# A change to a kernel

A Trainium2 kernel in raw Bass. Each change is traced through the code before it is run; then its result is given, and at the end why.

## The inputs

From the reference program:

~~~python
kernel_name = 'mk_decoder_preln_d2_seqx_r4_310a38'
~~~

The reference program's inputs, by name, type and shape:

~~~text
x: float32 [2, 1024, 256]
ctx_1024: float32 [2, 154, 256]
mask_SxS2_bk0: bool [1024, 154]
L0_attn_norm_g: float32 [256]
L0_attn_norm_b: float32 [256]
L0_attn_qw: float32 [256, 256]
L0_attn_kw: float32 [256, 256]
L0_attn_vw: float32 [256, 256]
L0_attn_ow: float32 [256, 256]
L0_attn_ob: float32 [256]
L0_attn_ffn_norm_g: float32 [256]
L0_attn_ffn_norm_b: float32 [256]
L0_attn_w1: float32 [512, 256]
L0_attn_b1: float32 [512]
L0_attn_w2: float32 [256, 512]
L0_attn_b2: float32 [256]
L0_xattn_w_q: float32 [256, 256]
L0_xattn_w_k: float32 [256, 256]
L0_xattn_w_v: float32 [256, 256]
L0_xattn_w_o: float32 [256, 256]
L0_ffn_rhs: float32 [256, 256]
L1_attn_Wq: float32 [256, 256]
L1_attn_Wk: float32 [256, 256]
L1_attn_Wv: float32 [256, 512]
L1_attn_Wg: float32 [256, 512]
L1_attn_gk_w1: float32 [256, 16]
L1_attn_gk_w2: float32 [16, 256]
L1_attn_gk_b: float32 [256]
L1_attn_Wo: float32 [512, 256]
L1_attn_rms_w: float32 [128]
L1_xattn_wq: float32 [256, 256]
L1_xattn_wk: float32 [256, 256]
L1_xattn_wv: float32 [256, 256]
L1_xattn_wo: float32 [256, 256]
L1_ffn_w1: float32 [1024, 256]
L1_ffn_conv_w: float32 [1024, 1, 3]
L1_ffn_conv_b: float32 [1024]
L1_ffn_w2: float32 [256, 1024]
~~~

## The kernel

This version passes the check below. Parts that the changes do not touch are left out, as marked.

~~~python
from contextlib import ExitStack
import math
import numpy as np
import concourse.bass as bass
from concourse import mybir
F32 = mybir.dt.float32
BF16 = mybir.dt.bfloat16
U8 = mybir.dt.uint8
ALU = mybir.AluOpType
ACT = mybir.ActivationFunctionType
AXX = mybir.AxisListType.X
P = 128
B, T, D = 2, 1024, 256
N = B * T
NT = N // P
BLK = 512
NB = N // BLK
SUB = BLK // P
KD = D // P
H, DH = 16, 16
NP = H // 2
CTX = 154
PAIR = 2 * CTX
MT = (103, 103, 102)
F1 = 2 * D
GH, GK, GV = 4, 64, 128
LR = 16
FH = 1024
NC = FH // P
# ... lines 30 to 35 stand in the diff
FIRST_DMAS = 16 * len(FIRST)
EARLY = ("group_mean", "ob", "gn1", "vw", "qw", "kw", "ow", "col_parity", "decay", "k_decay", "q_decay", "chunk_decay", "same_head",
         "b2", "gn2", "w1", "b1", "w2")
ONE = 1
def gammas():
    g = np.exp(np.linspace(math.log(1 / 32), math.log(1 / 512), H).astype(np.float32)).astype(np.float32)
    return (np.float32(1.0) - g).astype(np.float64)
def constants():
# ... lines 44 to 53 left out
    dm = np.zeros((P, 4, 2, 2, P))
    for grp in range(4):
        for kk in range(2):
            for par in range(2):
                h = 8 * kk + 2 * grp + par
                dm[:, grp, kk, par] = np.where(n >= m, g[h] ** np.maximum(n - m, 0), 0) / math.sqrt(DH)
    c["decay"] = dm.reshape(P, -1)
    c["k_decay"] = g[dim_head][None, :] ** (P - 1 - p)[:, None]
    qd = np.stack([g[dim_head[kk * P:(kk + 1) * P]][:, None] ** (p + 1)[None, :] for kk in range(2)], 1)
# ... lines 63 to 65 left out
    c["keep"] = np.broadcast_to(np.array([[0.0, 1.0] * B]), (P, NB))
# ... lines 67 to 69 left out
    v_mask, den = np.zeros((P, 3, P)), np.zeros((P, 3, 32))
    sel = np.zeros((4, 32, PAIR))
    at = 0
    for j, w in enumerate(MT):
        par = (at + np.arange(w)) // CTX
        v_mask[:w, j] = par[:, None] == (np.arange(P) // DH % 2)[None, :]
        den[:w, j] = par[:, None] == (np.arange(32) // DH)[None, :]
        at += w
    for r in range(PAIR):
        sel[:, r // CTX, r] = -1
        sel[:, 2 + r // CTX, r] = -1
    c["v_mask"] = v_mask.reshape(P, -1)
    c["den_rows"] = den.reshape(P, -1)
    c["halo_keep"] = np.broadcast_to(np.array([[0., 1., 1., 0., 0., 1., 1., 0.]]), (P, 2 * NB))
# ... lines 84 to 87 left out
class Chain:
    def __init__(self, eng, sem):
        self.eng, self.sem, self.base, self.n, self.off = eng, sem, 0, 0, 0
    def begin(self, i, per):
        self.per, self.n, self.off = per, 0, i * per
    def link(self, ins):
        self.n += 1
        ins.then_inc(self.sem, 1)
        self.eng.wait_ge(self.sem, self.off + (self.base + self.n) + ONE)
# ... lines 97 to 99 left out
        self.n, self.off = 0, 0
# ... lines 101 to 117 left out
        ins = nc.vector.tensor_scalar(
            xn[:, s * D:(s + 1) * D], R.x[:, tokens(i, s)],
            R.mv[:, bass.ds(i * (2 * SUB) + 2 * s, 1)], R.rstd[:, bass.ds(i * SUB + s, 1)],
            ALU.subtract, ALU.mult)
    ins.then_inc(last_sem, 1)
def turn(nc, ps, xn, ident, last_sem, bank0=0):
# ... lines 124 to 133 left out
        ins = nc.vector.bn_stats(R.st[:, 6 * s:6 * s + 6], R.x[:, tokens(i, s)])
# ... lines 135 to 137 left out
        ins = nc.vector.bn_aggr(R.st_mv[:, 2 * s:2 * s + 2], R.st[:, 6 * s:6 * s + 6])
    chain.link(ins)
    chain.link(nc.vector.tensor_scalar(R.mv[:, bass.ds(i * (2 * SUB), 2 * SUB)], R.st_mv[:, :], 1.0, None, ALU.mult))
def rstd_stage(nc, R, name, loaded=False):
    R.sem.next_stage()
    with ExitStack() as ctx:
# ... lines 144 to 148 left out
        def _(dve):
# ... lines 150 to 153 left out
            nc.vector.tensor_scalar(R.rv[:, :], R.mv[:, :].rearrange("p (t c) -> p t c", c=2)[:, :, 1],
                                    EPS, None, ALU.add).then_inc(own, 1)
# ... lines 156 to 199 left out
        def sb(n, w):
            return ctx.enter_context(nc.sbuf_tensor(f"{name}_{n}", [P, w], F32))
# ... lines 202 to 204 left out
        ps = ctx.enter_context(nc.psum_tensor(f"{name}_ps", [P, 512], F32))
# ... lines 206 to 243 left out
def to_channels_stage(nc, R, A):
    R.sem.next_stage()
    with ExitStack() as ctx:
# ... lines 247 to 249 left out
        xn = ctx.enter_context(nc.sbuf_tensor("ch_xn", [P, SUB * D], F32))
        ps = ctx.enter_context(nc.psum_tensor("ch_ps", [P, 2, 512], F32))
# ... lines 252 to 273 left out
        def _(pool):
            pool.wait_ge(R.s_c, FIRST_DMAS)
            with pool.Fori(0, NB) as i:
                pool.wait_ge(xn_ready, i + 1 + ONE)
                nc.gpsimd.tensor_tensor(
                    R.y[:, tokens(i, 0, SUB)].rearrange("p (s d) -> p s d", d=D),
                    xn[:, :].rearrange("p (s d) -> p s d", d=D),
                    R.t["ob"][:, :].unsqueeze(1).to_broadcast([P, SUB, D]), ALU.add).then_inc(y_saved, 1)
# ... lines 282 to 292 left out
        def _(act):
            with act.Fori(0, NB) as i:
                for k in range(KD):
                    act.wait_ge(turned, i * 2 + k + 1 + ONE)
                    nc.scalar.activation(R.xt[:, bass.ds(i * BLK + k * N, BLK)], ps[:, k, :], ACT.Copy).then_inc(xt_saved, 1)
# ... lines 298 to 301 left out
def retention_stage(nc, R):
    R.sem.next_stage()
    with ExitStack() as ctx:
        def sem(n):
            return (R.sem(f"ret_{n}"))
        def sb(n, w):
            return ctx.enter_context(nc.sbuf_tensor(f"ret_{n}", [P, w], F32))
# ... lines 309 to 321 left out
        ps = ctx.enter_context(nc.psum_tensor("ret_ps", [P, 8, 512], F32))
        KV, Y, O, U = 4, 5, 6, 7
# ... lines 324 to 338 left out
        def _(dve):
# ... lines 340 to 343 left out
            for st, s, i, c in schedule(dve):
# ... lines 345 to 384 left out
                elif st == "O":
                    dve.wait_ge(su_ready, c + 1 + ONE)
                    dve.wait_ge(state_ready, c + i + 1 + ONE)
                    nc.vector.tensor_tensor(
                        upd[:, :].rearrange("p (k n) -> p k n", k=KD), ps[:, U, 0:D].rearrange("p (k n) -> p k n", k=KD),
                        W["same_head"][:, :].unsqueeze(1).to_broadcast([P, KD, P]), ALU.mult).then_inc(upd_own, 1)
# ... lines 391 to 396 left out
                elif st == "Y":
# ... lines 398 to 402 left out
                    nc.vector.scalar_tensor_tensor(ynew[:, :], ps[:, Y, 0:D], rq[:, s:s + 1], R.y[:, tokens(i, s)],
                                                   ALU.mult, ALU.add).then_inc(y_made, 1)
# ... lines 405 to 411 left out
        def _(pool):
            pool.wait_ge(R.s_r, R.all_r)
            for st, s, i, c in schedule(pool):
# ... lines 415 to 422 left out
                elif st == "Y":
                    pool.wait_ge(y_made, c + 1 + ONE)
                    nc.gpsimd.tensor_tensor(R.y[:, tokens(i, s)], ynew[:, :], W["b2"][:, :], ALU.add).then_inc(y_kept, 1)
# ... lines 426 to 511 left out
        def _(act):
            for st, s, i, c in schedule(act):
                if st == "J":
# ... lines 515 to 522 left out
                    nc.scalar.activation(kt[:, :].rearrange("p (k n) -> p k n", k=KD), ps[:, 2:4, :], ACT.Copy).then_inc(kt_saved, 1)
# ... lines 524 to 535 left out
                elif st == "A":
                    act.wait_ge(o_ready, c + 1 + ONE)
                    act.wait_ge(y_ready, c + ONE)
                    nc.scalar.activation(ot[:, :], ps[:, O, 0:D], ACT.Copy).then_inc(o_saved, 1)
# ... lines 540 to 545 left out
def ffn_stage(nc, R):
    R.sem.next_stage()
    with ExitStack() as ctx:
        def sem(n):
            return (R.sem(f"ffn_{n}"))
        def sb(n, w):
            return ctx.enter_context(nc.sbuf_tensor(f"ffn_{n}", [P, w], F32))
        xg_ready, h_ready, act_ready, out_ready, xy_added, x_done, own, carrier = (
            sem(n) for n in "xg_ready h_ready act_ready out_ready xy_added x_done own carrier".split())
        HB = BLK // 2
        xg, hs = ([sb(f"{n}{h}", w) for h in range(2)] for n, w in (("xg", KD * HB), ("hs", 4 * HB)))
        ps = ctx.enter_context(nc.psum_tensor("ffn_ps", [P, 8, 512], F32))
# ... lines 558 to 560 left out
        before = lambda n: max(n - 1, 0) if isinstance(n, int) else n - 1
        def schedule(eng):
# ... lines 563 to 568 left out
            for st in ("H1", "V0", "V1"):
                yield st[0], int(st[1]), NB - 1, (NB - 1) * 2 + int(st[1])
        @block.vector
        def _(dve):
            chain = Chain(dve, own)
            for st, h, i, n in schedule(dve):
                if st == "G":
                    dve.wait_ge(h_ready, before(n) + ONE)
                    for k in range(KD):
                        ins = nc.vector.tensor_scalar(
                            xg[h][:, k * HB:(k + 1) * HB], R.xt[:, bass.ds(i * BLK + k * N + h * HB, HB)],
                            R.g_scale[:, bass.ds(i + k * 4, 1)], R.g_shift[:, bass.ds(i + k * 4, 1)], ALU.mult, ALU.add)
                    ins.then_inc(xg_ready, 1)
                elif st == "V":
                    dve.wait_ge(out_ready, n + 1 + ONE)
                    dve.wait_ge(xy_added, i + 1 + ONE)
                    nc.vector.tensor_tensor(R.x[:, tokens(i, 2 * h, 2)], ps[:, OUT + h, :], R.x[:, tokens(i, 2 * h, 2)], ALU.add).then_inc(x_done, 1)
                    if h == 1:
                        dve.wait_ge(x_done, i * 2 + 2 + ONE)
                        chain.begin(i, 3)
                        block_stats(nc, R, chain, carrier, i)
        @block.gpsimd
        def _(pool):
            with pool.Fori(0, NB) as i:
                pool.wait_ge(x_done, i * 2 + ONE)
                nc.gpsimd.tensor_tensor(R.x[:, tokens(i, 0, SUB)], R.x[:, tokens(i, 0, SUB)], R.y[:, tokens(i, 0, SUB)],
                                        ALU.add).then_inc(xy_added, 1)
# ... lines 596 to 616 left out
        def _(act):
            for st, h, i, n in schedule(act):
                if st == "H":
                    act.wait_ge(h_ready, n + 1 + ONE)
                    act.wait_ge(out_ready, before(n) + ONE)
                    for m in range(4):
                        ins = nc.scalar.activation(hs[h][:, m * HB:(m + 1) * HB], ps[:, 2 * h + m // 2, (m % 2) * HB:(m % 2 + 1) * HB],
                                                   ACT.Silu, bias=W["b1"][:, m:m + 1])
# ... lines 625 to 635 stand in the diff
        else:
# ... lines 637 to 645 stand in the diff
                if u + 2 < XA_UNITS:
                    yield "M", n, u + 2
            elif st == "W2":
                if u > 0:
                    yield "W", 2, u - 1
            elif st == "N":
                if u > 0:
                    yield "N", 0, u - 1
            elif st == "Q":
                if i + 1 < NB:
                    yield "Q", i + 1, u
            elif st in "xX":
                if i + 2 < NB:
                    yield st, i + 2, u
            elif st in "OS":
                if i > 0:
                    yield st, i - 1, u
            else:
                yield st[0], n, u
    yield "W", 2, XA_UNITS - 1
    for st in "NOS":
        yield st, NB - 1 if st != "N" else 0, XA_UNITS - 1
def xattn_stage(nc, R, layer):
    zero_mask = layer == 0
    L = f"xa{layer}_"
    R.sem.next_stage()
    with ExitStack() as ctx:
        def sem(n):
            return (R.sem(L + n))
# ... lines 675 to 685 stand in the diff
        qt = [sb(f"qt{n}", KD * BLK) for n in range(2)]
# ... lines 687 to 701 stand in the diff
        wq, wk, wv, wo = (W[f"x{layer}_{n}"] for n in ("wq", "wk", "wv", "wo"))
        block = ctx.enter_context(nc.Block())
        def penalty(u, n, g):
            if zero_mask:
                return pen[u % 3][:, (n * 2 + g) * PAIR:(n * 2 + g + 1) * PAIR]
# ... lines 707 to 717 stand in the diff
            else:
                uses = []
            for key, by in uses:
                slot[key] = len(reader)
                reader.append(by)
        def bank(st, n, u, h=0):
            return (0, 2, 6)[slot[st, n, u, h] % 3]
        def wait_free(pe, st, n, u, h=0):
            before = slot[st, n, u, h] - 3
            if before >= 0:
                signal, count = reader[before]
                pe.wait_ge(signal, count + ONE)
        @block.vector
# ... lines 731 to 750 stand in the diff
                    normalise(nc, R, dve, n, xn, xn_ready)
                elif st == "K":
                    dve.wait_ge(k_ready, 1 + ONE)
                    for b in range(B):
                        for k in range(KD):
                            ins = nc.vector.tensor_tensor(
                                kb[b][k][:, :].rearrange("p (a k) -> p a k", a=2),
                                ps[:, bank(st, n, u) + b, k * CTX:(k + 1) * CTX].unsqueeze(1).to_broadcast([P, 2, CTX]),
                                W["parity"][:, :].unsqueeze(2).to_broadcast([P, 2, CTX]), ALU.mult)
                    ins.then_inc(k_saved, 1)
                elif st == "V":
                    dve.wait_ge(v_ready, n + 1 + ONE)
                    for j in range(3):
                        ins = nc.vector.tensor_tensor(
                            vb[n][0:MT[j], j * D:(j + 1) * D].rearrange("p (k d) -> p k d", k=KD),
                            ps[0:MT[j], bank(st, n, u) + j // 2, (j % 2) * D:(j % 2 + 1) * D].rearrange("p (k d) -> p k d", k=KD),
# ... lines 767 to 804 stand in the diff
                        dve.wait_ge(out_ready, i - 1 + ONE)
                    nc.vector.tensor_tensor(ot[i % 2][:, kk * BLK:(kk + 1) * BLK], ps[:, NUM, :], rd[:, :], ALU.mult).then_inc(o_saved, 1)
                elif st == "O":
                    dve.wait_ge(out_ready, n + 1 + ONE)
                    out = bank(st, n, u)
                    nc.vector.tensor_tensor(
                        R.x[:, tokens(n, 0, SUB)].rearrange("p (b n) -> p b n", b=2), ps[:, out:out + 2, :],
                        R.x[:, tokens(n, 0, SUB)].rearrange("p (b n) -> p b n", b=2), ALU.add).then_inc(x_done, 1)
                elif st == "S":
                    dve.wait_ge(x_done, n + 1 + ONE)
                    tail.begin(n, 3)
                    block_stats(nc, R, tail, carrier, n)
        @block.gpsimd
        def _(pool):
            pool.wait_ge(opened, ONE)
            if not zero_mask:
                nc.gpsimd.tensor_copy(mf[:, :], W["mask"][:, :]).then_inc(mask_own, 1)
# ... lines 822 to 847 stand in the diff
                    pe.wait_ge(xn_ready, n + 1 + ONE)
                    wait_free(pe, st, n, u)
                    turn(nc, ps, xn, W["ident"][:, :], turned, bank(st, n, u))
                elif st == "Q":
                    pe.wait_ge(xt_saved, n + 1 + ONE)
                    wait_free(pe, st, n, u)
                    for q in range(KD):
                        for k in range(KD):
                            ins = nc.tensor.matmul(ps[:, bank(st, n, u) + q, :], wq[:, k * D + q * P:k * D + (q + 1) * P], xt[:, k * BLK:(k + 1) * BLK],
                                                   start=(k == 0), stop=(k == KD - 1))
                    ins.then_inc(q_ready, 1)
                elif st == "K":
                    wait_free(pe, st, n, u)
                    for b in range(B):
                        for q in range(KD):
                            for k in range(KD):
                                ins = nc.tensor.matmul(ps[:, bank(st, n, u) + b, q * CTX:(q + 1) * CTX], wk[:, k * D + q * P:k * D + (q + 1) * P],
                                                       W["ctx"][:, (b * KD + k) * PAIR:(b * KD + k) * PAIR + CTX], start=(k == 0), stop=(k == KD - 1))
                    ins.then_inc(k_ready, 1)
                elif st == "V":
                    wait_free(pe, st, n, u)
                    for j in range(3):
                        for k in range(KD):
                            at = (n * KD + k) * PAIR + ROW0[j]
                            ins = nc.tensor.matmul(ps[0:MT[j], bank(st, n, u) + j // 2, (j % 2) * D:(j % 2 + 1) * D], W["ctx"][:, at:at + MT[j]],
                                                   wv[:, k * D:(k + 1) * D], start=(k == 0), stop=(k == KD - 1))
                    ins.then_inc(v_ready, 1)
                elif st == "M":
                    pe.wait_ge(q_saved, i + 1 + ONE)
                    pe.wait_ge(k_saved, 1 + ONE)
                    for h in range(2):
                        wait_free(pe, st, n, u, h)
                        for g in range(2):
                            r = slice(32 * (2 * h + g), 32 * (2 * h + g) + 32)
                            ins = nc.tensor.matmul(ps[:, bank(st, n, u, h) + g, 0:PAIR], qt[i % 2][r, kk * BLK + n * P:kk * BLK + (n + 1) * P],
                                                   kb[b][kk][r, :], start=True, stop=True)
                        ins.then_inc(sc_ready, 1)
                elif st == "P":
                    pe.wait_ge(parts_ready, u + 1 + ONE)
                    wait_free(pe, st, n, u)
                    for s in range(SUB):
                        ins = nc.tensor.transpose(ps[:, bank(st, n, u), 0:256].bitcast(BF16)[:, s * P:(s + 1) * P], parts[:, s * P:(s + 1) * P], R.ident_b[:, :])
                    ins.then_inc(mt_ready, 1)
                elif st == "T":
# ... lines 892 to 894 left out
                    for g in range(4):
                        r = slice(32 * g, 32 * g + 32)
                        nc.tensor.matmul(ps[0:MT[n], bank(st, n, u, g // 2) + g % 2, :], kb[b][kk][r, rows_j], qt[i % 2][r, kk * BLK:(kk + 1) * BLK],
                                         start=True, stop=True)
                    pe.wait_ge(mt_saved, u + 1 + ONE)
                    for g in range(4):
                        r = slice(32 * g, 32 * g + 4)
                        nc.tensor.matmul(ps[0:MT[n], bank(st, n, u, g // 2) + g % 2, :], R.shift_rows[r, rows_j], mt[u % 2][r, :],
                                         start=False, stop=True, skip_group_check=True)
                    if zero_mask:
                        pe.wait_ge(zero_found, u * 8 + 8 + ONE)
                    else:
                        pe.wait_ge(mask_ready, 1 + ONE)
                    for g in range(4):
                        for s in range(SUB):
                            ins = nc.tensor.matmul(ps[0:MT[n], bank(st, n, u, g // 2) + g % 2, s * P:(s + 1) * P],
                                                   penalty(u, 2 * s + g // 2, g % 2)[:, rows_j], R.ident_b[:, :],
                                                   start=False, stop=True, skip_group_check=True)
                        if g % 2:
                            ins.then_inc(t_ready, 1)
                elif st == "W":
                    pe.wait_ge(e_ready, u * 6 + n * 2 + 2 + ONE)
                    pe.wait_ge(v_saved, B + ONE)
                    if n == 0:
                        pe.wait_ge(o_saved, u + ONE)
                    for part in range(2):
                        for g in range(4):
                            c = n * D + kk * P + 32 * g
# ... lines 923 to 926 left out
                elif st == "O":
                    pe.wait_ge(o_saved, n * 2 + 2 + ONE)
                    wait_free(pe, st, n, u)
                    for s in range(SUB):
                        for k in range(KD):
                            ins = nc.tensor.matmul(ps[:, bank(st, n, u) + s // 2, (s % 2) * D:(s % 2 + 1) * D], ot[n % 2][:, k * BLK + s * P:k * BLK + (s + 1) * P],
                                                   wo[:, k * D:(k + 1) * D], start=(k == 0), stop=(k == KD - 1))
                    ins.then_inc(out_ready, 1)
        @block.scalar
# ... lines 936 to 942 stand in the diff
                    act.wait_ge(turned, n + 1 + ONE)
                    act.wait_ge(q_ready, n + ONE)
                    nc.scalar.activation(xt[:, :].rearrange("p (k n) -> p k n", k=KD), ps[:, at:at + 2, :], ACT.Copy).then_inc(xt_saved, 1)
                elif st == "Q":
                    act.wait_ge(q_ready, n + 1 + ONE)
# ... lines 948 to 961 stand in the diff
                elif st == "T":
                    for h in range(2):
                        act.wait_ge(t_ready, u * 6 + n * 2 + h + 1 + ONE)
                        if u > 0:
                            act.wait_ge(w_done, (u - 1) * 3 + n + 1 + ONE)
                        at = bank(st, n, u, h)
                        nc.scalar.activation(w[n][0:MT[n], h * 2 * BLK:(h + 1) * 2 * BLK].rearrange("p (g n) -> p g n", g=2), ps[0:MT[n], at:at + 2, :],
                                             ACT.Exp).then_inc(e_ready, 1)
                elif st == "N":
# ... lines 971 to 977 stand in the diff
    R.sem.next_stage()
    with ExitStack() as ctx:
        def sem(n):
            return (R.sem(f"i8_{n}"))
        def sb(n, w, dt=F32):
            return ctx.enter_context(nc.sbuf_tensor(f"i8_{n}", [P, w], dt))
        (rs_ready, rs_row_ready, wq_ready, xq_ready, turned, xt_saved, out_ready, x_done, own, round_own, tail_own, carrier) = (
            sem(n) for n in "rs_ready rs_row_ready wq_ready xq_ready turned xt_saved out_ready x_done own round_own tail_own carrier".split())
        wmax, wrow, wf, wq = sb("wmax", KD), sb("wrow", D), sb("wf", KD * D), sb("wq", KD * D, BF16)
        winv = sb("winv", D)
        xn, am, ri, ls = sb("xn", SUB * D), sb("am", SUB), sb("ri", SUB), sb("ls", NT)
        xq, xt, sc = sb("xq", SUB * D, BF16), sb("xt", KD * BLK, BF16), sb("sc", SUB * D)
        ps = ctx.enter_context(nc.psum_tensor("i8_ps", [P, 8, 512], F32))
# ... lines 991 to 994 left out
        def _(dve):
            chain = Chain(dve, own)
            chain.begin(0, 9)
            chain.link(nc.vector.tensor_reduce(wmax[:, :], W["rhs_t"][:, :].rearrange("p (k n) -> p k n", k=KD), AXX, ALU.max,
# ... lines 999 to 1004 left out
            chain.link(nc.vector.tensor_tensor(wf[:, :].rearrange("p (k n) -> p k n", k=KD), W["rhs"][:, :].rearrange("p (k n) -> p k n", k=KD),
                                               winv[:, :].unsqueeze(1).to_broadcast([P, KD, D]), ALU.mult))
            chain.link(nc.vector.tensor_scalar(wf[:, :], wf[:, :], MAGIC, MAGIC, ALU.add, ALU.subtract))
# ... lines 1008 to 1013 left out
            def rounded(i):
                rounding.begin(i, 5)
                dve.wait_ge(xq_ready, i + ONE)
                for s in range(SUB):
                    ins = nc.vector.tensor_scalar(
                        xn[:, s * D:(s + 1) * D], R.x[:, tokens(i, s)],
                        R.mv[:, bass.ds(i * (2 * SUB) + 2 * s, 1)], R.rstd[:, bass.ds(i * SUB + s, 1)], ALU.subtract, ALU.mult)
                rounding.link(ins)
                rounding.link(nc.vector.tensor_reduce(am[:, :], xn[:, :].rearrange("p (s d) -> p s d", d=D), AXX, ALU.max,
# ... lines 1023 to 1027 left out
                for s in range(SUB):
                    ins = nc.vector.tensor_scalar(xn[:, s * D:(s + 1) * D], xn[:, s * D:(s + 1) * D], ri[:, s:s + 1], MAGIC, ALU.mult, ALU.add)
                rounding.link(ins)
                nc.vector.tensor_scalar(xq[:, :], xn[:, :], -MAGIC, None, ALU.add).then_inc(xq_ready, 1)
# ... lines 1032 to 1083 left out
def gla_stage(nc, R):
    R.sem.next_stage()
    with ExitStack() as ctx:
        def sem(n):
            return (R.sem(f"gla_{n}"))
        def sb(n, w, dt=F32):
            return ctx.enter_context(nc.sbuf_tensor(f"gla_{n}", [P, w], dt))
# ... lines 1091 to 1105 left out
        ps = ctx.enter_context(nc.psum_tensor("gla_ps", [P, 8, 512], F32))
# ... lines 1107 to 1130 left out
        def _(dve):
# ... lines 1132 to 1137 left out
            for st, s, i, c in schedule(dve):
# ... lines 1139 to 1142 left out
                elif st == "L":
# ... lines 1144 to 1146 left out
                    nc.vector.tensor_tensor(z[:, :].rearrange("p (s d) -> p s d", d=D), ps[:, 0:2, :].rearrange("p b (s d) -> p (b s) d", d=D),
                                            W["gk_b"][:, :].unsqueeze(1).to_broadcast([P, SUB, D]), ALU.add).then_inc(z_ready, 1)
                    dve.wait_ge(z_ready, i + 1 + ONE)
                    nc.vector.scalar_tensor_tensor(zn[:, :], z[:, :], -1.0, z[:, :], ALU.mult, ALU.min).then_inc(zneg_ready, 1)
                elif st == "N" and head_of(i):
                    dve.wait_ge(l_ready, i + 1 + ONE)
                    dve.wait_ge(kt_mm, i * SUB + ONE)
                    nc.vector.scalar_tensor_tensor(g[:, :], z[:, :], 0.0, zn[:, :], ALU.min, ALU.subtract).then_inc(g_ready, 1)
# ... lines 1155 to 1170 left out
                elif st == "M":
# ... lines 1172 to 1182 left out
                    nc.vector.scalar_tensor_tensor(a[:, :], ps[:, 4, :], 3e38, W["causal"][:, :], ALU.min, ALU.mult).then_inc(a_ready, 1)
# ... lines 1184 to 1201 left out
                elif st == "w":
                    dve.wait_ge(out_mm, i * 2 + s + 1 + ONE)
                    nc.vector.tensor_tensor(R.x[:, tokens(i, 2 * s, 2)], ps[:, out_bank(i, s), :], R.x[:, tokens(i, 2 * s, 2)], ALU.add).then_inc(x_done, 1)
# ... lines 1205 to 1209 left out
        def _(pool):
            with pool.Fori(0, NB) as i:
                pool.wait_ge(gate_e, i + 1 + ONE)
                nc.gpsimd.tensor_tensor(gate[:, :].rearrange("p (s n) -> p s n", s=SUB), gate[:, :].rearrange("p (s n) -> p s n", s=SUB),
                                        W["rms_w"][:, :].unsqueeze(1).to_broadcast([P, SUB, 512]), ALU.mult).then_inc(gate_ready, 1)
        @block.tensor
        def _(pe):
# ... lines 1217 to 1222 left out
            for st, s, i, c in schedule(pe):
# ... lines 1224 to 1299 left out
                elif st == "t":
# ... lines 1301 to 1304 left out
                    for t, bank in enumerate(turn_banks(i, s)):
                        for h in range(GH):
                            at = (2 * s + t) * 512 + h * P
# ... lines 1308 to 1319 left out
        def _(act):
            for st, s, i, c in schedule(act):
                b = s % 2
                if st == "X":
                    act.wait_ge(turned, i + 1 + ONE)
                    act.wait_ge(v_mm, i * SUB + ONE)
                    nc.scalar.activation(xt[:, :].rearrange("p (k n) -> p k n", k=KD), ps[:, 0:2, :], ACT.Copy).then_inc(xt_saved, 1)
                elif st == "1":
                    act.wait_ge(g1_mm, i + 1 + ONE)
                    act.wait_ge(gl_mm, i + ONE)
                    nc.scalar.activation(g1[0:LR, :], ps[0:LR, 2, :], ACT.Copy).then_inc(g1_saved, 1)
                elif st == "Q":
                    act.wait_ge(q_mm, i + 1 + ONE)
                    act.wait_ge(q1_ready, i * SUB + ONE)
                    nc.scalar.activation(qt[:, :].rearrange("p (k n) -> p k n", k=KD), ps[:, 4:6, :], ACT.Copy).then_inc(q_saved, 1)
# ... lines 1335 to 1337 left out
                elif st == "K":
                    act.wait_ge(k_mm, i + 1 + ONE)
                    nc.scalar.activation(kt[:, 0:BLK], ps[:, 2, :], ACT.Copy)
                    nc.scalar.activation(kt[:, BLK:2 * BLK], ps[:, 6, :], ACT.Copy).then_inc(k_saved, 1)
                elif st == "N":
                    if head_of(i):
                        act.wait_ge(e_ready, i + 1 + ONE)
                        nc.scalar.activation(zn[:, :], zn[:, :], ACT.Ln, bias=1.0).then_inc(l_ready, 1)
                    if tail_of(i):
                        act.wait_ge(sq_ready, i * SUB + ONE)
                        act.wait_ge(on_ready, i * 2 - 2 + ONE)
                        nc.scalar.activation(rr[:, :], ss[:, :], ACT.Ln, scale=1.0 / GV, bias=R.eps[:, 0:1]).then_inc(log_ready, 1)
# ... lines 1350 to 1356 left out
                elif st == "P":
# ... lines 1358 to 1372 left out
                    nc.scalar.activation(v[b][:, :], ps[:, 2, :], ACT.Copy).then_inc(v_saved, 1)
# ... lines 1374 to 1382 left out
                elif st == "t":
# ... lines 1384 to 1388 left out
                    nc.scalar.activation(turned_o(i, s)[:, 512:1024], ps[:, second, :], ACT.Copy).then_inc(ot_saved, 1)
BN_STEPS = "h0 h1 H0 h2 H1 h3 H2 h4 H3 h5 H4 h6 H5 H6 h7 H7 R0 R1 Q0 R2 Q1 R3 V0 Q2 V1 Q3 V2 V3".split()
def bitnet_stage(nc, R):
    R.sem.next_stage()
    with ExitStack() as ctx:
        def sem(n):
            return (R.sem(f"bn_{n}"))
        def sb(n, w, dt=F32):
            return ctx.enter_context(nc.sbuf_tensor(f"bn_{n}", [P, w], dt))
# ... lines 1398 to 1404 left out
        ps = ctx.enter_context(nc.psum_tensor("bn_ps", [P, 8, 512], F32))
        W = R.t
        ws, wm, winv = sb("ws", 2), sb("wm", 2), sb("winv", 2)
        def ternary(engine, eng, n, wq, signal, first):
# ... lines 1409 to 1411 left out
            engine.tensor_scalar(wf[:, :], wf[:, :], -1.0, MAGIC, ALU.max, ALU.add).then_inc(signal, 1)
            eng.wait_ge(signal, first + 2 + ONE)
            engine.tensor_scalar(wq[:, :], wf[:, :], -MAGIC, None, ALU.add).then_inc(signal, 1)
        with ExitStack() as ctx1:
            def sb1(n, w, dt=F32):
                return ctx1.enter_context(nc.sbuf_tensor(f"bn_{n}", [P, w], dt))
            junk = sb1("junk", KD * FH)
            xn, xq, am, sc, ri = sb1("xn", SUB * D), sb1("xq", SUB * D, BF16), sb1("am", SUB), sb1("sc", SUB), sb1("ri", SUB)
            with nc.Block() as block:
                @block.vector
                def _(dve):
                    chain = Chain(dve, xn_own)
                    with dve.Fori(0, NB) as i:
# ... lines 1425 to 1440 left out
                        nc.vector.tensor_scalar(xq[:, :], xn[:, :], -MAGIC, None, ALU.add).then_inc(xq_ready, 1)
# ... lines 1442 to 1468 left out
                def _(act):
                    nc.scalar.activation(junk[:, :], W["bw1"][:, :], ACT.Abs, accum_out=ws[:, 0:1]).then_inc(sums_own, 1)
                    act.wait_ge(sums_own, 1 + ONE)
                    nc.scalar.activation(junk[:, :], W["bw2"][:, :], ACT.Abs, accum_out=ws[:, 1:2]).then_inc(sums_ready, 1)
                    with act.Fori(0, NB) as i:
# ... lines 1474 to 1477 left out
                        nc.scalar.activation(srow[:, bass.ds(i * BLK + 1, BLK)], ps[:, 2, :], ACT.Copy).then_inc(xt_saved, 1)
# ... lines 1479 to 1484 left out
        with nc.Block() as block:
# ... lines 1486 to 1494 left out
            def _(dve):
                for st, c, i, n, used in schedule(dve):
# ... lines 1497 to 1506 left out
                    elif st == "H":
                        dve.wait_ge(t0_ready, n + 1 + ONE)
                        dve.wait_ge(hs_ready, n + 1 + ONE)
                        nc.vector.scalar_tensor_tensor(t0[b][:, :], hs[b][:, 1:BLK + 1], W["conv_w"][:, 3 * c + 1:3 * c + 2], t0[b][:, :],
                                                       ALU.mult, ALU.add).then_inc(tap_ready, 1)
# ... lines 1512 to 1514 left out
                        nc.vector.scalar_tensor_tensor(f[:, c * BLK:(c + 1) * BLK], hs[b][:, 2:BLK + 2], W["conv_w"][:, 3 * c + 2:3 * c + 3], t0[b][:, :],
                                                       ALU.mult, ALU.add).then_inc(conv_ready, 1)
                    elif st == "R":
# ... lines 1518 to 1528 left out
                        nc.vector.tensor_scalar(hh[b][:, :].rearrange("p (b n) -> p b n", b=2), tr, ri2[:, c:c + 1], MAGIC,
                                                ALU.mult, ALU.add).then_inc(r_ready, 1)
                    elif st == "V":
                        dve.wait_ge(out_mm, n + 1 + ONE)
                        nc.vector.scalar_tensor_tensor(R.x[:, tokens(i, c)], ps[:, OUT, 0:D], os[:, c:c + 1], R.x[:, tokens(i, c)],
                                                       ALU.mult, ALU.add).then_inc(x_done, 1)
# ... lines 1535 to 1574 left out
            def _(act):
                for st, c, i, n, used in schedule(act):
# ... lines 1577 to 1580 left out
                    if st == "h":
                        act.wait_ge(hs_ready, n + 1 + ONE)
                        act.wait_ge(conv_ready, used + ONE)
                        nc.scalar.activation(t0[b][:, :], hs[b][:, 0:BLK], ACT.Identity, scale=W["conv_w"][:, 3 * c:3 * c + 1],
                                             bias=W["conv_b"][:, c:c + 1]).then_inc(t0_ready, 1)
# ... lines 1586 to 1588 left out
                    elif st == "R":
                        act.wait_ge(r_ready, n + 1 + ONE)
                        act.wait_ge(qt_mm, used + ONE)
                        nc.scalar.activation(hq[b][:, :], hh[b][:, :], ACT.Copy, bias=-MAGIC).then_inc(q_ready, 1)
                    elif st == "Q":
                        act.wait_ge(qt_mm, n + 1 + ONE)
                        act.wait_ge(out_mm, used + ONE)
                        nc.scalar.activation(hqt[b][:, :], ps[:, QT, :].bitcast(BF16), ACT.Copy).then_inc(qt_saved, 1)
# ... lines 1597 to 1606 left out
def program(nc, A, out, stages=99, only=None):
    R = Space()
    with ExitStack() as ctx:
        def sb(n, w, dt=F32):
            return ctx.enter_context(nc.sbuf_tensor(n, [P, w], dt))
        R.x, R.mv, R.rv, R.rstd = sb("x_res", NT * D), sb("mv", 2 * NT), sb("rv", NT), sb("rstd", NT)
        R.st, R.st_mv = sb("st", 6 * SUB), sb("st_mv", 2 * SUB)
        R.order = [n for n in A if n not in ("x", "shift_rows")]
        early = ctx.enter_context(ExitStack())
        R.t = {n: sb(f"w_{n}", A[n].shape[1], A[n].dtype) for n in R.order if n not in EARLY}
        R.eps, R.tiny = R.t["eps"], R.t["tiny"]
        R.ident_b, R.shift_rows = sb("ident_b", P, BF16), sb("shift_rows_b", PAIR, BF16)
        R.t.update({n: early.enter_context(nc.sbuf_tensor(f"w_{n}", [P, A[n].shape[1]], A[n].dtype)) for n in EARLY})
        R.sem = Semaphores(nc)
        R.s_x = [ctx.enter_context(nc.semaphore(f"x{b}_loaded")) for b in range(B)]
        R.s_c, R.s_r, R.s_w = (ctx.enter_context(nc.semaphore(n)) for n in ("first_loaded", "layer0_loaded", "weights_loaded"))
        R.second = [n for n in R.order if n in SECOND]
        R.third = [n for n in R.order if n not in FIRST and n not in SECOND]
        R.all_r, R.all_w = 16 * len(R.second), 16 * len(R.third)
# ... lines 1626 to 1658 left out
def layout(inp):
# ... lines 1660 to 1678 left out
    mask = n["mask_SxS2_bk0"].reshape(T // P, P, CTX).transpose(1, 0, 2).reshape(P, -1)
# ... lines 1680 to 1702 left out
~~~

## The check

Each version is built for the chip and then run in the instruction-level simulator with its race detector on. The run must end, and the outputs must be finite and agree with the reference within bounds. A version can fail by a data race, a semaphore race, a deadlock, NaN or inf, wrong values, a read of memory that it has not written, or a refusal by the build. The simulator fills memory that was never written with NaN and refuses most reads of bytes that still belong to an earlier tile.

## Change 1, to the kernel above

~~~diff
--- before.py
+++ after.py
@@ -30,6 +30,7 @@
 EPS = 1e-5
 MAGIC = 12582912.0
 BIG = 1e30
+LOWER, UPPER = 1.0 - 2.0 ** -13, 1.0 + 2.0 ** -13
 FIRST = ("shift_rows", "ident", "group_mean", "ob", "gn1")
 SECOND = ("vw", "qw", "kw", "ow", "parity", "col_parity", "decay", "k_decay", "q_decay", "chunk_decay", "same_head", "keep",
           "b2", "gn2", "w1", "b1", "w2")
@@ -625,11 +626,11 @@
                     ins.then_inc(act_ready, 1)
 ROW0 = (0, MT[0], MT[0] + MT[1])
 XA_UNITS = NB * KD
-XA_FIRST = "x K X Q M0 M1 M2 M3 V0 P V1 m0 x1 X1".split()
-XA_EVEN = "T0 M1 W2 M2 N Q M3 W0 T1 m0 W1 P x T2".split()
-XA_ODD = "T0 M1 W2 M2 N O X M3 W0 T1 m0 W1 P T2 S".split()
-def xattn_schedule():
-    for st in XA_FIRST:
+XA_FIRST = ("x K X Q x1 M0 M1 M2 V0 M3 p X1 P m0 V1".split(), "x X K Q x1 V0 M0 M1 X1 M2 M3 p V1 P m0".split())
+XA_UNIT = (("M1 W2 N x T0 M2 Q T1 M3 W0 T2 p m0 W1 P".split(), "X M1 W2 T0 M2 N O S T1 M3 W0 p T2 m0 W1 P".split()),
+           ("W2 N T0 M1 T1 M2 Q M3 W0 T2 x W1 p P m0".split(), "W2 N T0 M1 X M2 O T1 S W0 T2 M3 W1 p m0 P".split()))
+def xattn_schedule(layer):
+    for st in XA_FIRST[layer]:
         n = int(st[1:] or 0)
         if st[0] == "m":
             yield "M", n, 1
@@ -637,9 +638,9 @@
             yield st[0], n, 0
     for u in range(XA_UNITS):
         i, kk = u // KD, u % KD
-        for st in XA_ODD if kk else XA_EVEN:
+        for st in XA_UNIT[layer][kk]:
             n = int(st[1:] or 0)
-            if st[0] in "MP":
+            if st[0] in "MPp":
                 if u + 1 < XA_UNITS:
                     yield st[0], n, u + 1
             elif st[0] == "m":
@@ -675,11 +676,11 @@
         def sb(n, w, dt=F32):
             return ctx.enter_context(nc.sbuf_tensor(L + n, [P, w], dt))
         (xn_ready, turned, xt_saved, q_ready, q_saved, k_ready, k_saved, v_ready, v_saved,
-         sc_ready, sc_copied, zero_found, sc_made, max_made, parts_ready, mt_ready, mt_saved, t_ready,
+         sc_ready, zero_found, max_made, parts_ready, mt_ready, mt_saved, t_ready,
          e_ready, w_done, rd_own, rd_ready, o_saved, out_ready, x_done, mask_ready, mask_own, parts_own, tail_own,
          cleared, carrier, opened) = (
             sem(n) for n in "xn_ready turned xt_saved q_ready q_saved k_ready k_saved v_ready v_saved "
-            "sc_ready sc_copied zero_found sc_made max_made parts_ready mt_ready mt_saved t_ready "
+            "sc_ready zero_found max_made parts_ready mt_ready mt_saved t_ready "
             "e_ready w_done rd_own rd_ready o_saved out_ready x_done mask_ready mask_own parts_own tail_own "
             "cleared carrier opened".split())
         xn, xt = sb("xn", SUB * D), sb("xt", KD * BLK)
@@ -687,15 +688,15 @@
         kb = [[sb(f"kb{b}{kk}", PAIR) for kk in range(KD)] for b in range(B)]
         vb = [sb(f"vb{b}", 3 * D) for b in range(B)]
         mx = [sb(f"mx{n}", SUB * 8) for n in range(2)]
-        m1, m2 = sb("m1", SUB * 8), sb("m2", SUB * 8)
+        m1 = sb("m1", SUB * 8)
         parts, mt = sb("parts", SUB * P, BF16), [sb(f"mt{n}", BLK, BF16) for n in range(2)]
         w = [sb(f"w{j}", 4 * BLK) for j in range(3)]
         rd, ot = sb("rd", BLK), [sb(f"ot{n}", KD * BLK) for n in range(2)]
-        sc = [sb(f"sc{n}", 2 * PAIR) for n in range(4)]
+        junk = sb("junk", 8 * CTX, BF16)
         if zero_mask:
             pen = [sb(f"pen{n}", 8 * 2 * PAIR, BF16) for n in range(3)]
         else:
-            mb, mf = sb("mb", NT // B * PAIR, BF16), sb("mf", NT // B * CTX)
+            mb, mf, far = sb("mb", NT // B * PAIR, BF16), sb("mf", NT // B * CTX), sb("far", NT // B * CTX)
         ps = ctx.enter_context(nc.psum_tensor(L + "ps", [P, 8, 512], F32))
         NUM, DEN = 4, 5
         W = R.t
@@ -707,11 +708,11 @@
             s = u // KD % (NB // B) * SUB + n // 2
             return mb[:, s * PAIR:(s + 1) * PAIR]
         slot, reader = {}, []
-        for st, n, u in xattn_schedule():
+        for st, n, u in xattn_schedule(layer):
             if st == "T":
                 uses = [((st, n, u, h), (e_ready, u * 6 + n * 2 + h + 1)) for h in range(2)]
             elif st == "M":
-                uses = [((st, n, u, h), (sc_copied, u * 8 + n * 2 + h + 1)) for h in range(2)]
+                uses = [((st, n, u, h), (max_made, u * 8 + n * 2 + h + 1)) for h in range(2)]
             elif st in "XQOPKV":
                 uses = [((st, n, u, 0), {"X": (xt_saved, n + 1), "Q": (q_saved, n + 1), "O": (x_done, n + 1), "P": (mt_saved, u + 1),
                                          "K": (k_saved, 1), "V": (v_saved, n + 1)}[st])]
@@ -731,20 +732,28 @@
         def _(dve):
             dve.wait_ge(opened, ONE)
             shifts, tail = Chain(dve, parts_own), Chain(dve, tail_own)
-            to_max = []
-            def maximum(u, n):
-                m = u * 8 + n
-                dve.wait_ge(sc_made, m + 1 + ONE)
-                src = sc[n % 4][:, :].rearrange("p (h k) -> p h k", k=CTX)
-                if u > 1 and n == 0:
+            def zeros(u, m):
+                if u > 2:
+                    dve.wait_ge(t_ready, (u - 2) * 6 + ONE)
+                at = bank("M", m // 2, u, m % 2)
+                nc.vector.tensor_scalar(pen[u % 3][:, m * 2 * PAIR:(m + 1) * 2 * PAIR].rearrange("p (g k) -> p g k", g=2), ps[:, at:at + 2, 0:PAIR],
+                                        0.0, -BIG, ALU.is_equal, ALU.mult).then_inc(zero_found, 1)
+                dve.wait_ge(zero_found, u * 8 + m + 1 + ONE)
+            def maximum(u, m):
+                if u > 1 and m == 0:
                     dve.wait_ge(parts_ready, u - 1 + ONE)
-                nc.vector.tensor_reduce(mx[u % 2][:, n * 4:n * 4 + 4], src, AXX, ALU.max).then_inc(max_made, 1)
-            def maxima():
-                for at in to_max:
-                    maximum(*at)
-                to_max.clear()
+                if u * 8 + m > 1:
+                    dve.wait_ge(max_made, u * 8 + m - 1 + ONE)
+                s = u // KD % (NB // B) * SUB + m // 2
+                for h in range(4):
+                    at, off = m % 2 * 4 + h, (h % 2) * CTX
+                    mask = penalty(u, m, h // 2)[:, off:off + CTX] if zero_mask else far[:, s * CTX:(s + 1) * CTX]
+                    ins = nc.vector.tensor_tensor_reduce(
+                        junk[:, at * CTX:(at + 1) * CTX], ps[:, bank("M", m // 2, u, m % 2) + h // 2, off:off + CTX], mask,
+                        1.0, -3e38, ALU.add, ALU.max, mx[u % 2][:, m * 4 + h:m * 4 + h + 1])
+                ins.then_inc(max_made, 1)
             nc.vector.memset(parts[:, :], 0.0).then_inc(cleared, 1)
-            for st, n, u in xattn_schedule():
+            for st, n, u in xattn_schedule(layer):
                 i, kk = u // KD, u % KD
                 if st == "x":
                     dve.wait_ge(turned, n + ONE)
@@ -767,38 +776,23 @@
                             W["v_mask"][0:MT[j], j * P:(j + 1) * P].unsqueeze(1).to_broadcast([MT[j], KD, P]), ALU.mult)
                     ins.then_inc(v_saved, 1)
                 elif st == "M":
-                    if n != 2:
-                        maxima()
-                    if zero_mask:
-                        for h in range(2):
-                            m = n * 2 + h
-                            dve.wait_ge(sc_copied, u * 8 + m + 1 + ONE)
-                            if u > 2:
-                                dve.wait_ge(t_ready, (u - 2) * 6 + ONE)
-                            nc.vector.tensor_scalar(pen[u % 3][:, m * 2 * PAIR:(m + 1) * 2 * PAIR], sc[m % 4][:, :], 0.0, -BIG,
-                                                    ALU.is_equal, ALU.mult).then_inc(zero_found, 1)
-                    if n == 2:
-                        maxima()
-                    to_max.extend([(u, n * 2), (u, n * 2 + 1)])
-                elif st == "P":
-                    if u in (0, XA_UNITS - 1):
-                        maxima()
+                    if not zero_mask and u == 0 and n == 0:
+                        dve.wait_ge(mask_ready, 1 + ONE)
+                    for m in (n * 2, n * 2 + 1):
+                        dve.wait_ge(sc_ready, u * 8 + m + 1 + ONE)
+                        if zero_mask:
+                            zeros(u, m)
+                        maximum(u, m)
+                elif st == "p":
                     dve.wait_ge(max_made, u * 8 + 8 + ONE)
                     dve.wait_ge(cleared, 1 + ONE)
                     dve.wait_ge(mt_ready, u + ONE)
-                    shifts.begin(u, 4 if zero_mask else 8)
-                    shifts.link(nc.vector.tensor_scalar(m1[:, :], mx[u % 2][:, :], 1.0 - 2.0 ** -13, 0.25, ALU.mult, ALU.add))
-                    shifts.link(nc.vector.tensor_scalar(m2[:, :], mx[u % 2][:, :], 1.0 + 2.0 ** -13, 0.25, ALU.mult, ALU.add))
-                    shifts.link(nc.vector.tensor_tensor(m1[:, :], m1[:, :], m2[:, :], ALU.max))
-                    if not zero_mask:
-                        shifts.link(nc.vector.tensor_scalar(m2[:, :], m1[:, :], -0.5 * BIG, BIG, ALU.is_lt, ALU.mult))
-                        shifts.link(nc.vector.tensor_scalar(m2[:, :], m2[:, :], BIG, None, ALU.mult))
-                        shifts.link(nc.vector.tensor_tensor(m2[:, :], m2[:, :], m2[:, :], ALU.subtract))
-                        shifts.link(nc.vector.tensor_tensor(m1[:, :], m1[:, :], m2[:, :], ALU.add))
+                    shifts.begin(u, 2)
+                    shifts.link(nc.vector.scalar_tensor_tensor(m1[:, :], mx[u % 2][:, :], UPPER / LOWER, mx[u % 2][:, :], ALU.mult, ALU.max))
                     pt = parts[:, :].rearrange("p (s g x) -> p s g x", s=SUB, g=4)
                     m3 = m1[:, :].rearrange("p (s g a) -> p s g a", s=SUB, a=2)
-                    shifts.link(nc.vector.tensor_copy(pt[:, :, :, 0:2], m3))
-                    nc.vector.tensor_tensor(pt[:, :, :, 2:4], m3, pt[:, :, :, 0:2], ALU.subtract).then_inc(parts_ready, 1)
+                    shifts.link(nc.vector.tensor_scalar(pt[:, :, :, 0:2], m3, LOWER, None, ALU.mult))
+                    nc.vector.scalar_tensor_tensor(pt[:, :, :, 2:4], m3, LOWER, pt[:, :, :, 0:2], ALU.mult, ALU.subtract).then_inc(parts_ready, 1)
                 elif st == "N":
                     dve.wait_ge(rd_ready, u + 1 + ONE)
                     if i > 1:
@@ -822,26 +816,14 @@
                 pool.wait_ge(mask_own, 1 + ONE)
                 nc.gpsimd.tensor_scalar(mf[:, :], mf[:, :], -1.0, BIG, ALU.add, ALU.mult).then_inc(mask_own, 1)
                 pool.wait_ge(mask_own, 2 + ONE)
+                nc.gpsimd.tensor_scalar(far[:, :], mf[:, :], BIG, 0.0, ALU.mult, ALU.add)
                 nc.gpsimd.tensor_copy(
                     mb[:, :].rearrange("p (s a k) -> p s a k", s=NT // B, a=2),
                     mf[:, :].rearrange("p (s k) -> p s k", k=CTX).unsqueeze(2).to_broadcast([P, NT // B, 2, CTX])).then_inc(mask_ready, 1)
-                pool.wait_ge(mask_ready, 1 + ONE)
-            for st, n, u in xattn_schedule():
-                if st == "M":
-                    for h in range(2):
-                        m = n * 2 + h
-                        if zero_mask:
-                            pool.wait_ge(zero_found, u * 8 + m + 1 + ONE)
-                            nc.gpsimd.tensor_tensor(sc[m % 4][:, :], sc[m % 4][:, :], pen[u % 3][:, m * 2 * PAIR:(m + 1) * 2 * PAIR],
-                                                    ALU.add).then_inc(sc_made, 1)
-                        else:
-                            pool.wait_ge(sc_copied, u * 8 + m + 1 + ONE)
-                            nc.gpsimd.tensor_tensor(sc[m % 4][:, :].rearrange("p (g k) -> p g k", g=2), sc[m % 4][:, :].rearrange("p (g k) -> p g k", g=2),
-                                                    penalty(u, m, 0).unsqueeze(1).to_broadcast([P, 2, PAIR]), ALU.add).then_inc(sc_made, 1)
         @block.tensor
         def _(pe):
             pe.wait_ge(opened, ONE)
-            for st, n, u in xattn_schedule():
+            for st, n, u in xattn_schedule(layer):
                 i, kk = u // KD, u % KD
                 b = i // (NB // B)
                 if st == "X":
@@ -936,7 +918,7 @@
         def _(act):
             act.wait_ge(opened, ONE)
             nc.scalar.preload_act_table_set("natural_log_exp_and_others")
-            for st, n, u in xattn_schedule():
+            for st, n, u in xattn_schedule(layer):
                 i, kk = u // KD, u % KD
                 at = bank(st, n, u) if (st, n, u, 0) in slot else 0
                 if st == "X":
@@ -948,14 +930,6 @@
                     if n > 1:
                         act.wait_ge(t_ready, (n - 1) * 12 + ONE)
                     nc.scalar.activation(qt[n % 2][:, :].rearrange("p (k n) -> p k n", k=KD), ps[:, at:at + 2, :], ACT.Copy, scale=0.25).then_inc(q_saved, 1)
-                elif st == "M":
-                    for h in range(2):
-                        m = n * 2 + h
-                        act.wait_ge(sc_ready, u * 8 + m + 1 + ONE)
-                        if u * 8 + m >= 4:
-                            act.wait_ge(max_made, u * 8 + m - 3 + ONE)
-                        at = bank(st, n, u, h)
-                        nc.scalar.activation(sc[m % 4][:, :].rearrange("p (g k) -> p g k", g=2), ps[:, at:at + 2, 0:PAIR], ACT.Copy).then_inc(sc_copied, 1)
                 elif st == "P":
                     act.wait_ge(mt_ready, u + 1 + ONE)
                     nc.scalar.activation(mt[u % 2][:, :], ps[:, at, 0:256].bitcast(BF16), ACT.Copy).then_inc(mt_saved, 1)
@@ -971,7 +945,7 @@
                     act.wait_ge(w_done, u * 3 + 3 + ONE)
                     if u > 0:
                         act.wait_ge(o_saved, u + ONE)
-                    nc.scalar.activation(rd[:, :], ps[:, DEN, :], ACT.Ln, bias=R.tiny[:, 0:1]).then_inc(rd_own, 1)
+                    nc.scalar.activation(rd[:, :], ps[:, DEN, :], ACT.Ln, bias=R.tiny[:, 0:1] if zero_mask else 0.0).then_inc(rd_own, 1)
                     act.wait_ge(rd_own, u + 1 + ONE)
                     nc.scalar.activation(rd[:, :], rd[:, :], ACT.Exp, scale=-1.0).then_inc(rd_ready, 1)
 def int8_stage(nc, R):
~~~

### Trace

1. The hunks in order.
- `LOWER, UPPER` are added.
- `XA_FIRST` and `XA_UNIT` become per-layer step lists, with a new step `p`.
- The semaphores `sc_copied` and `sc_made` go.
- `m2` and four `sc` buffers go; `junk` (bf16) and, for layer 1, `far` come.
- M slots are now released by `max_made`.
- DVE gets `zeros` and a new `maximum`, which read PSUM directly.
- The shift computation moves from `P` to `p` and has two links.
- Pool writes `far` and loses its M loop.
- ACT loses its M branch.
- The Ln bias becomes 0.0 in layer 1.

2. Space. `sc` freed 4*616*4 = 9856 bytes per partition and `m2` freed 128. `junk` takes 8*154*2 = 2464 and `far` takes 1232*4 = 4928. The total shrinks.

3. Schedule: do M steps stay in index order, as counts `u*8+m+1` need? Layer 0 opens M0 M1 M2 M3 for u=0, then m0, which is M0 of u=1. Unit 0 yields M1 M2 M3 of unit 1, then m0, which is M0 of unit 2. All four unit lists keep M1, M2, M3 before m0, and p after M3 and before P. At u=7 the guards drop M, p, P and m0; at u=6, of these, only m0 drops. The tail yields W2(7), N(7), O(3), S(3). The order holds.

4. Deadlock: does any wait name a later step?
- Q: m0 in even unit 2i is block i+1 and needs `q_saved` i+2. Q(i+1) stands before m0 in both even lists. Q(i+1) needs X(i+1), from the opening or the previous odd unit.
- x(i+2) waits for `turned` i+2, thus X(i+1), which is earlier. In the openings X0 precedes x1, which precedes X1, and Q0 precedes X1, as ACT's `q_ready, n` wait needs.
- T(u) needs `mt_saved` u+1, from P(u) in unit u-1. ACT T2 needs W2(u-1), listed earlier in unit u.
- W0(u) needs `o_saved` u, from N(u-1), which precedes W0 in each list. V0 and V1 are both in the openings.
- O(i-1) in unit 2i+1 needs N(2i-1), yielded in unit 2i. DVE N of block i needs `out_ready` i-1, meaning O(i-2), from unit 2i-1.
- `wait_free` looks three slots back, and each reader acts at its own step.

Every printed wait points backward, so no cycle forms there.

5. PSUM release. The M entry is `(max_made, u*8 + n*2 + h + 1)`. DVE waits for `sc_ready` u*8+m+1, set after both g matmuls. `zeros` reads both banks, then four reductions read them, and the last increments `max_made`. VectorE is strict FIFO, so that increment follows all reads of the pair. The next owner of that pair waits for it. No PE write can meet the read. ACT no longer touches M slots.

6. `pen`. `zeros(u, m)` writes `pen[u % 3]`; for u=3 it waits for `t_ready` 6, all T matmuls of unit 0. M0(3) stands in unit 1, after T2(0). For u=7 the count is 30, units 0 to 4. The reader `maximum` is on the same engine, where the Trainium skill's VectorE page says the drain does not protect a read after write; `dve.wait_ge(zero_found, u * 8 + m + 1 + ONE)` closes that. PE reads `pen` after `zero_found` u*8+8.

7. `junk` and `mx`. Half m%2 of `junk` is rewritten two M halves later. Index 2 waits for `max_made` 1, index 0's completion; index 63 waits for 62. `mx[u % 2]` is overwritten at u=2, m=0 after `parts_ready` 1, so p(0) has finished. p(u) reads `mx` after `max_made` u*8+8. Four reductions write columns m*4+h, 32 columns for m up to 7, filling the tile of SUB*8 = 32.

8. Operands of `tensor_tensor_reduce`: one tensor in PSUM, one in SBUF, legal for VectorE. Shapes are all [P, 154]: bank h//2 and offset (h%2)*154 match the old grouping (g, a). The bf16 output is scratch only; the accumulator output lands in fp32 `mx`. The builder's signature for this call is not printed; the argument order matches scale, initial value, two ops, accumulator.

9. `far`: who writes it before DVE reads? Pool writes it without an increment, then the `tensor_copy` increments `mask_ready`. DVE waits for `mask_ready` 1 before the first M. Does that cover `far`? The Trainium skill's GPSIMD page says an instruction completes when all eight cores finish, and each core takes N+1 only after its share of N; hence the copy's increment implies `far` is done. Both only read `mf`, already covered by `mask_own` 2. `far` is indexed s = i%2*4 + m//2, at most 7, inside 8*154 columns.

10. Values in `far`. An allowed key gives 0*1e30 + 0 = 0. A masked one gives -1e30*1e30, which is -inf in fp32. Does it reach an output? Score plus -inf is -inf, and max with -3e38 or an allowed score discards it; `junk` is never read. For rows with an allowed key `mx` is a finite score. T uses `mb` with -1e30, not `far`. A row with no allowed key would hit Ln(0), but its reference would then not be a finite softmax either. No inf*0 or inf-inf is formed, so only a check on scratch infinities could object.

11. Shift. For x>0: max(x*U/L, x)*L = x*U. For x<0: x*L, above x. Each is at least the maximum, so exp stays near 1 or below; each is above it by only about 2^-13 of its size, so the largest key's exp stays near 1 and DEN stays above zero in layer 1, which makes bias 0.0 safe. The dropped 0.25 cancels between numerator and denominator. The bf16 head is written by a linked op, then `m3*LOWER - head` fills columns 2 to 4, the same split as before. -3e38*U/L stays below fp32's limit in size.

12. `shifts.begin(u, 2)` matches the two links in both layers. `m1` and `parts` are rewritten only after `mt_ready` u, which PE raises after reading parts of u-1, itself behind `parts_ready`. `cleared` guards the memset. ACT's write of `mt[u%2]` at P(u) follows `mt_ready` u+1, and PE issues P(u) after T(u-2), completing in order.

13. Remaining doubts are the unprinted T wait lines and hidden stage resets, which the change leaves alone. The riskiest new access is DVE's direct read of M banks; the `max_made` entry in `reader`, together with the `sc_ready` wait, closes it. Next is `far`, closed by `mask_ready`. No certain fault was found, so the forecast is a pass, with a small allowance for the -inf in scratch.

Verdict before the run: it passes the check (chance of passing: 81 in 100).

### Result

The version produced NaN or inf.

~~~text
NonfiniteError: xa1_far has 15104 nonfinite elements, 76.62337662337663%
~~~

## Trying a fix

Step 10 found this -inf but waved it through. `xa1_far` is layer 1's `far`; its masked entries, -1e30 times `BIG`, overflow. The 15104 elements are 76.62 % of 19712, one [128, 154] slice, as `maximum` reads it. The factor must stay finite yet dwarf `mb`.

~~~diff
--- before.py
+++ after.py
@@ -817,5 +817,5 @@
                 nc.gpsimd.tensor_scalar(mf[:, :], mf[:, :], -1.0, BIG, ALU.add, ALU.mult).then_inc(mask_own, 1)
                 pool.wait_ge(mask_own, 2 + ONE)
-                nc.gpsimd.tensor_scalar(far[:, :], mf[:, :], BIG, 0.0, ALU.mult, ALU.add)
+                nc.gpsimd.tensor_scalar(far[:, :], mf[:, :], 1e8, 0.0, ALU.mult, ALU.add)
                 nc.gpsimd.tensor_copy(
                     mb[:, :].rearrange("p (s a k) -> p s a k", s=NT // B, a=2),
~~~

Masked entries become -1e38, finite in fp32 and in the bf16 `junk`, above the seed -3e38 and far below any plausible score, so a row with an allowed key keeps its maximum. No count or buffer size changes. The remaining risk is a fault that the first one hid in the rest of layer 1: the Ln bias of 0.0, the new shift, or the ordering of `far` through `mask_ready`. A pass is likely. Chance of passing: 85 in 100.

The patched version passed the check.

The run confirms that a finite `far` clears the message and that no other fault shows; the patched version was not run on a chip. The patch removes the infinity where it is made and adds no wait. "The factor must stay finite yet dwarf `mb`" names the wrong quantity: `BIG` is finite too, and it is the product with `mf` that has to stay finite. The run does not show how far below `mb` a masked value has to lie.

## Why change 1 failed

The rule comes from the message: this check refuses a nonfinite fp32 operand that DVE reads, even in a buffer that is no output. Before the change, layer 1 added the finite penalty in `mb`; `BIG` was multiplied by `BIG` only behind `m1 < -0.5 * BIG`, so only for a row with no allowed key.

On a chip, by the code alone, -inf plus a finite score is -inf, and `ALU.max` with -3e38 or an allowed score discards it; T uses `mb`. So likely only the checker objects; the chip was not run.

The trace in hindsight. Step 10 found the fact and dismissed it with "only a check on scratch infinities could object". The stated check lists "NaN or inf" among the failures without limiting it to outputs, and `far` is an intermediate that DVE reads at the first M of layer 1. Step 13 then allowed only "a small allowance" for an infinity that is certain for any mask holding a zero, and ranked the M bank reads as riskier.

Step 9 concluded that the copy's increment covers `far`; the GPSIMD page's per-core order supports that, and the run of the patched version does not contradict it. Step 11 holds for rows with an allowed key.

Step 10's aside that a row with no allowed key would hit Ln(0) is wrong: in the failing version such a row's `mx` is the start value -3e38, and subtracting that shift drives `ACT.Exp` to inf, not to 0. The step's "No inf*0 or inf-inf is formed" likely fails for such a row as well: its infinite weights would meet the zeros that `v_mask` leaves in `vb`, in W matmuls whose lines are partly left out. The reported failure turns on neither.

To carry over. When a new mask or bias is built by scaling a tensor that was already scaled, multiply out the constants against the fp32 limit. An infinity in an intermediate buffer that is read fails this check even if a later max discards it.
